# A change to a kernel

A Trainium2 kernel in raw Bass. Each change is traced through the code before it is run; then its result is given, and at the end why.

## The inputs

From the reference program:

~~~python
kernel_name = 'mk_conv_preact_d4_conv_nchw384_r4_98ae3f'
~~~

The reference program's inputs, by name, type and shape:

~~~text
x: float32 [16, 96, 16, 16]
L0_conv_row_a_logit: float32 [16]
L0_conv_row_U: float32 [16, 8]
L0_conv_row_V: float32 [16, 8]
L0_conv_row_Win: float32 [16, 96]
L0_conv_row_bin: float32 [16]
L0_conv_row_Wg: float32 [16, 96]
L0_conv_row_bg: float32 [16]
L0_conv_row_Wout: float32 [96, 16]
L0_conv_row_bout: float32 [96]
L0_conv_row_Wskip: float32 [96, 96]
L0_conv_row_bskip: float32 [96]
L0_conv_col_a_logit: float32 [16]
L0_conv_col_U: float32 [16, 8]
L0_conv_col_V: float32 [16, 8]
L0_conv_col_Win: float32 [16, 96]
L0_conv_col_bin: float32 [16]
L0_conv_col_Wg: float32 [16, 96]
L0_conv_col_bg: float32 [16]
L0_conv_col_Wout: float32 [96, 16]
L0_conv_col_bout: float32 [96]
L0_conv_col_Wskip: float32 [96, 96]
L0_conv_col_bskip: float32 [96]
L0_conv_g1_w: float32 [16, 96]
L0_conv_g1_b: float32 [16]
L0_conv_g2_w: float32 [96, 16]
L0_conv_g2_b: float32 [96]
L0_conv_norm_w: float32 [96]
L0_conv_norm_b: float32 [96]
L1_conv_conv_w: float32 [96, 192]
L1_conv_conv_b: float32 [96]
L1_conv_bn_gamma: float32 [96]
L1_conv_bn_beta: float32 [96]
L1_conv_bn_mean: float32 [96]
L1_conv_bn_var: float32 [96]
L2_conv_weight_coord: float32 [1, 4, 2]
L2_conv_radius: float32 [1, 4, 1, 1]
L2_conv_weights: float32 [1, 96, 4]
L3_conv_fft_filter: float32 [96, 8, 5]
L3_conv_w_in: float32 [96, 96]
L3_conv_w_dw: float32 [96, 1, 3, 3]
L3_conv_w_out: float32 [96, 48]
~~~

## The kernel

This version passes the check below. Parts that the changes do not touch are left out, as marked.

~~~python
import numpy as np
import concourse.bass as bass
from concourse import mybir
from contextlib import ExitStack
B, C, H, W = 16, 96, 16, 16
S, R, GR = 16, 8, 16
NP = 2
PAIRS = B // NP
PIX = H * W
N = NP * PIX
HALF = PIX // 2
LN = H * NP
K2, PAD2, NPT = 11, 5, 4
P8 = 8
NF = P8 * (P8 // 2 + 1)
# ... lines 16 to 31 stand in the diff
def weight_layout():
    cols, at = {}, 0
    for name, n in [("proj", 64), ("ln", GR + 1), ("group", C), ("ones", C), ("g1", GR), ("nw", 1), ("nb", 1), ("g1b", GR),
                    ("bin", 1), ("bg", 1), ("alog", 1), ("vt", 32), ("ut", 32), ("id32", 32), ("g2", C), ("g2b", 1),
                    ("skr", C), ("skc", C), ("halfid", C), ("dlhs", C), ("dbias", 4),
# ... lines 37 to 43 stand in the diff
def shape_constants():
    c = {}
    c["group"] = np.kron(np.eye(32), np.ones((3, 3))) / 6.0
    c["ones"] = np.full((C, C), 1.0 / C)
    c["halfid"] = 0.5 * np.eye(C)
# ... lines 49 to 54 stand in the diff
    c["dx"], c["dy"] = dx / PAD2, dy / PAD2
    c["bigx"] = np.where(np.abs(dx) <= PAD2, 0.0, BIG)
# ... lines 57 to 77 left out
    dft = np.zeros((P8, 2, P8, 2, 64))
# ... lines 79 to 84 left out
def build(nc, x, wts, out):
# ... lines 86 to 91 left out
    with ctx:
        def sb(name, shape):
            return ctx.enter_context(nc.sbuf_tensor(name, shape, F32))
# ... lines 95 to 97 left out
        def w(name, p0=0, p1=128):
            at, n = cols[name]
            return wt[p0:p1, at:at + n]
        x0, x1, x2, x3 = (sb(f"x{i}", [C, N]) for i in range(4))
        x2_late, x_out, x0v0 = sb("x2_late", [C, N]), sb("x_out", [C, N]), sb("x0v0", [C, N])
        v_hs = sb("v_hs", [128, N])
        v0 = v_hs[0:C, :]
        v1, v2, v3 = (sb(f"v{i}", [C, N]) for i in range(1, 4))
# ... lines 106 to 108 left out
        squares = sb("squares", [C, 4, NP, 2])
        moments = sb("moments", [C, 2, 4, NP])
# ... lines 111 to 116 stand in the diff
        gu_col = sb("gu_col", [32, N])
        gu_row = sb("gu_row", [32, N])
# ... lines 119 to 122 left out
        h1 = sb("h1", [GR, N])
        tanh_gate, d_half, gated = sb("tanh_gate", [C, N]), sb("d_half", [C, N]), sb("gated", [C, N])
# ... lines 125 to 136 stand in the diff
        dlhs = w("dlhs")
        dsum, dbias = sb("dsum", [C, C]), sb("dbias_half", [C, 1])
# ... lines 139 to 149 left out
        bank = [ctx.enter_context(nc.psum_tensor(f"bank{i}", [128, 512], F32)) for i in range(8)]
# ... lines 151 to 153 left out
        p_h, p_ssq = p_ln[:, 0:2 * NP * (GR + 1)].rearrange("p (a b) -> p a b", a=2 * NP), p_ln[:, 128:128 + 2 * NP]
        p_l1, p_h1, p_gate = bank[3], bank[3], bank[3]
        p_conv, p_xt = bank[4], bank[4]
# ... lines 157 to 169 stand in the diff
            if not isinstance(count, int) or count > 0:
                eng.wait_ge(s[name], count)
        def img(t, p0=0, p1=None):
            return t[p0:p1, :].rearrange("p (i h w) -> p i h w", i=NP, h=H)
        block = ctx.enter_context(nc.Block())
        @block.sync
        def _(sp):
            sp.dma_start(wt[:, :], wts).then_inc(s["weights_in"], 16)
            sp.dma_start(x0[:, :], x[:, 0:N]).then_inc(s["x_loaded"], 16)
            after(sp, "setup_dve", SETUP_DVE_STRIP)
            for m in range(2):
                for half in range(2):
                    first = strip[m * S:(m + 1) * S, :, :]
                    rows = bass.AP(tensor=first.tensor, offset=first.offset + (15 - half) * S,
# ... lines 184 to 196 stand in the diff
                    sp.dma_start(seq[:, 1, :, :].rearrange("p a n -> p (a n)"),
                                 gu_col[S:2 * S, :].rearrange("s (b n) -> s b n", b=8)).then_inc(s["seq_loaded"], 16)
                    after(sp, "gu_row_done", now)
                    sp.dma_start(seq[:, 0, :, :].rearrange("p a n -> p (a n)"),
                                 gu_row[0:S, :].rearrange("s (b n) -> s b n", b=8)).then_inc(s["seq_loaded"], 16)
# ... lines 202 to 207 stand in the diff
                                 ).then_inc(s["hs_loaded"], 16)
                    back = v_hs[C + S:128, :].rearrange("s (i b n) -> s i b n", i=NP, b=8)
# ... lines 210 to 218 stand in the diff
                step(k, FILL)
            for k in range(PAIRS - 1, STEPS):
                step(k, k)
            sp.wait_ge(s["stored"], 16 * PAIRS)
        @block.tensor
        def _(pe):
            mm = nc.tensor.matmul
            pe.wait_ge(s["weights_in"], 16)
            mm(bank[0][0:32, 0:32], w("vt", 0, 16), w("ut", 0, 16), start=True, stop=True).then_inc(s["setup_pe"], 1)
            mm(bank[1][0:32, 0:32], w("ut", 0, 16), w("vt", 0, 16), start=True, stop=True).then_inc(s["setup_pe"], 1)
# ... lines 229 to 237 left out
            mm(bank[2][0:C, 0:GR], w("ones", 0, C), gn1[:, :], start=True, stop=True).then_inc(s["setup_pe"], 1)
            mm(bank[3][:, 0:GR], w("nb", 0, C).broadcast_to([C, 128]), w("g1", 0, C), start=True, stop=True).then_inc(s["setup_pe"], 1)
            mm(bank[4][:, 0:C], w("expand", 0, NF), w("filt", 0, NF), start=True, stop=True).then_inc(s["setup_pe"], 1)
# ... lines 241 to 251 stand in the diff
                            last = mm(p_conv[:, co * NP * C:(co + 1) * NP * C],
                                      bumps[:, n, q:q + P8, :].rearrange("p a b -> p (a b)"),
# ... lines 254 to 279 stand in the diff
                    for c in range(2 * NP):
                        mm(p_h[:, c, :], v0[:, c * HALF:(c + 1) * HALF], w("ln", 0, C), start=True, stop=True)
                    after(pe, "v0sq_done", j + 1)
                    for c in range(2 * NP):
# ... lines 284 to 291 stand in the diff
                        for i in range(NP):
                            at = i * PIX + ci * HALF
# ... lines 294 to 310 stand in the diff
                    mm(p_l1[0:C, :], w("w2", 0, C), max_all[:, :], start=False, stop=True).then_inc(s["l1_done"], 1)
                if l0:
# ... lines 313 to 317 left out
                    for m in range(2):
                        for mo in range(2):
                            for ci in range(2):
                                lhs = toep[:, m, ci, mo * 128:(mo + 1) * 128]
                                if m == 0:
                                    dst = p_toep[:, mo * LN:(mo + 1) * LN]
                                else:
# ... lines 325 to 340 stand in the diff
                    if l1:
                        after(pe, "gelu1_done", k)
                    for c in range(2 * NP):
                        last = nc.tensor.transpose(p_h1[0:GR, c * HALF:(c + 1) * HALF], h1_pix[:, c, :], w("ident"))
# ... lines 345 to 360 stand in the diff
                   stats[:, a:b, :, :].rearrange("p a i (f t) -> p (a i f) t", f=2)[:, :, 1], start=True, stop=True)
                mm(p_gn[0:C, n:2 * n], w("group", 0, C), halves[:, a:b, :, :].rearrange("p a i f -> p (a i f)"),
                   start=True, stop=True).then_inc(s[event], 1)
# ... lines 364 to 370 left out
        def _(act):
            f = nc.scalar.activation
            act.wait_ge(s["weights_in"], 16)
            f(sig_a[:, 0:1], w("alog", 0, 32), ACT.Tanh, scale=0.5).then_inc(s["setup_act"], 1)
# ... lines 375 to 390 stand in the diff
                    f(tanh_g[:, :].rearrange(hiw, i=NP, w=W), img(p_proj, 32, 64), ACT.Tanh, bias=w("bg", 0, 32),
                      scale=0.5)
                    f(u_half[:, :].rearrange(hiw, i=NP, w=W), img(p_proj, 0, 32), ACT.Identity, bias=w("bin", 0, 32)
                      ).then_inc(s["proj_read"], 1)
# ... lines 395 to 405 stand in the diff
                    after(act, "seq_loaded", 32 * j)
# ... lines 407 to 417 stand in the diff
                    after(act, "x2_done", j)
                    f(gelu1[:, :], p_l1[0:C, :], ACT.Gelu, bias=bnb[:, :], scale=bns[:, :]).then_inc(s["gelu1_done"], 1)
                if l0:
# ... lines 421 to 423 left out
                    f(hs[:, :], p_toep[:, 0:4 * LN], ACT.Copy
                      ).then_inc(s["hs_read"], 1)
# ... lines 426 to 461 stand in the diff
                step(k, FILL)
            for k in range(PAIRS, STEPS):
                step(k, k)
# ... lines 465 to 471 stand in the diff
            pool.wait_ge(s["setup_pool"], 2)
            tt(bnr[:, :], bnv[:, :], w("mhalf", 0, C)[:, 0:1], ALU.pow).then_inc(s["setup_pool"], 1)
            pool.wait_ge(s["lines_loaded"], 64)
            for m in range(2):
                for half in range(2):
# ... lines 477 to 521 stand in the diff
                step(k, k)
            with pool.Fori(FILL, PAIRS) as k:
# ... lines 524 to 527 left out
        def _(dve):
            tt, ts, stt = nc.vector.tensor_tensor, nc.vector.tensor_scalar, nc.vector.scalar_tensor_tensor
# ... lines 530 to 613 left out
            def group_variance(a, b, events, n):
                m = (b - a) * NP
                dve.wait_ge(s[events[0]], n)
                nc.vector.tensor_reduce(moments[:, :, a:b, :], p_gn[0:C, 0:4 * m].rearrange(
                    "p (q a i f) -> p q a i f", q=2, a=b - a, i=NP), AX.X, ALU.add).then_inc(s[events[1]], 1)
                dve.wait_ge(s[events[1]], n)
                tt(msq[:, a:b, :], moments[:, 0, a:b, :], moments[:, 0, a:b, :], ALU.mult).then_inc(s[events[2]], 1)
                dve.wait_ge(s[events[2]], n)
                q = "p a i -> p (a i)"
                stt(gvar[:, a:b, :].rearrange(q), moments[:, 1, a:b, :].rearrange(q), GN_EPS,
                    msq[:, a:b, :].rearrange(q), ALU.add, ALU.subtract).then_inc(s[events[3]], 1)
            def normalise(st):
                for i in range(NP):
                    at = slice(i * PIX, (i + 1) * PIX)
                    last = ts(vs[st][:, at], xs[st][:, at], moments[:, 0, st, i:i + 1], rstd[:, st, i:i + 1],
# ... lines 629 to 635 stand in the diff
                        if st == 0:
                            dve.wait_ge(s["x_loaded"], 16 * (k + 1))
                        elif st == 1:
                            dve.wait_ge(s["x1_done"], k)
# ... lines 640 to 645 stand in the diff
                    after(dve, "x2_late_done", j + 1)
                    after(dve, "x_out_done", j)
# ... lines 648 to 718 stand in the diff
                    after(dve, "h1_pix_done", j)
                    tt(h_scaled[:, :, :], p_h[:, :, 0:GR], ln_rstd[:, :].unsqueeze(2).broadcast_to([128, 2 * NP, GR]),
                       ALU.mult).then_inc(s["h_scaled_done"], 1)
# ... lines 722 to 770 stand in the diff
                step(k, FILL)
            for k in range(PAIRS, STEPS):
                step(k, k)
def packed_weights(a):
    cols, n = weight_layout()
    wt = np.zeros((128, n), np.float32)
    def put(name, value, p0=0, c0=0):
        value = np.asarray(value)
        if value.ndim == 1:
            value = value[:, None]
        at = cols[name][0] + c0
        wt[p0:p0 + value.shape[0], at:at + value.shape[1]] = value
    for name, value in shape_constants().items():
# ... lines 784 to 816 left out
    taps = a["L3_conv_w_dw"].reshape(C, 9)
# ... lines 818 to 835 left out
~~~

## The check

Each version is built for the chip and then run in the instruction-level simulator with its race detector on. The run must end, and the outputs must be finite and agree with the reference within bounds. A version can fail by a data race, a semaphore race, a deadlock, NaN or inf, wrong values, a read of memory that it has not written, or a refusal by the build. The simulator fills memory that was never written with NaN and refuses most reads of bytes that still belong to an earlier tile.

## Change 1, to the kernel above

~~~diff
--- before.py
+++ after.py
@@ -16,16 +16,18 @@
 HID2 = C // 2
 MID = 64
 CP = MID + HID2
-HP = H + 2
-ROWS = NP * HP - 2
+WP = W + 2
+HP = H + 1
+ROWS = NP * HP - 1
 WIN = 3 * P8
 BIG = 1e30
 GN_EPS, LN_EPS, BN_EPS = 1e-5, 1e-6, 1e-5
-STEPS = PAIRS + 3
-FILL = 4
+STEPS = PAIRS + 4
+XW_DVE, XW_POOL = (0, 1), (2, 3)
+FILL = 5
 SETUP_DVE_A, SETUP_DVE_STRIP, SETUP_DVE_GN1, SETUP_DVE_ALL = 3, 14, 15, 38
 def active(step):
-    return (step < PAIRS, 1 <= step < PAIRS + 1, 2 <= step < PAIRS + 2, 3 <= step < STEPS, 3 <= step < STEPS)
+    return tuple(age <= step < PAIRS + age for age in (0, 1, 2, 3, 3, 4))
 def gn_range(step):
     on = [b for b, there in enumerate(active(step)[:3]) if there]
     return (on[0], on[-1] + 1) if on else None
@@ -37,7 +39,7 @@
                     ("w1", C), ("w2", C), ("cb", 1), ("gamma", 1), ("beta", 1), ("mean", 1), ("var", 1),
                     ("wc", 2 * NPT), ("rad", NPT), ("dx", W), ("bigx", W), ("dy", WIN), ("oney", WIN), ("wb", NPT * C),
                     ("win3", C), ("wout3", C), ("wdw", 9), ("filt", C), ("expand", 128), ("dft", 128), ("idft", 128),
-                    ("ident", 128), ("mhalf", 16)]:
+                    ("ident", 128), ("mhalf", 16), ("mone", 16)]:
         cols[name] = (at, n)
         at += n
     return cols, at
@@ -49,6 +51,7 @@
     c["id32"] = np.eye(32)
     c["ident"] = np.eye(128)
     c["mhalf"] = np.full((128, 16), -0.5)
+    c["mone"] = np.full((128, 16), -1.0)
     yl, xi = np.divmod(np.arange(128), W)
     xo, q = np.arange(W), np.arange(-P8, 2 * P8)
     dx, dy = xi[:, None] - xo[None], yl[:, None] - q[None]
@@ -111,6 +114,7 @@
         msq = sb("msq", [C, 4, NP])
         gvar = sb("gvar", [C, 4, NP])
         rstd = sb("rstd", [C, 4, NP])
+        neg_mean, shift = sb("neg_mean", [C, 4, NP]), sb("shift", [C, 4, NP])
         v0sq = sb("v0sq", [C, N])
         tanh_g, u_half = sb("tanh_g", [32, N]), sb("u_half", [32, N])
         ln_msq, ln_var, ln_rstd = (sb(n, [128, 2 * NP]) for n in ("ln_msq", "ln_var", "ln_rstd"))
@@ -125,12 +129,14 @@
         max_v1, max_v2, max_h, max_all = (sb(f"max{i}", [C, N]) for i in range(4))
         gelu1 = sb("gelu1", [C, N])
         bumps = sb("bumps", [128, NPT, WIN, W])
+        x_pix = sb("x_pix", [128, 2 * NP, C])
         xw = sb("xw", [128, NPT, 2, NP, C])
         y_pix = sb("y_pix", [128, 2, NP, C])
         t_pix = sb("t_pix", [128, 2 * NP, C])
         filt = sb("filt_spec", [128, C])
         spec = sb("spec", [128, 2 * NP, CP])
-        tpad = sb("tpad", [CP, NP, HP, HP])
+        tpad = sb("tpad", [CP, NP * HP + 1, WP])
+        tap_a, tap_b, two_taps = (sb(n, [CP, ROWS, W]) for n in ("tap_a", "tap_b", "two_taps"))
         conv = sb("conv", [CP, ROWS, W])
         gelu3, prod3 = sb("gelu3", [CP, N]), sb("prod3", [CP, N])
         gn1, hbias = sb("gn1", [C, GR]), sb("hbias", [128, GR])
@@ -157,13 +163,16 @@
         p_back, p_spec = bank[5], bank[5]
         p_t, p_inv = bank[6], bank[6]
         p_out = bank[7]
-        names = """weights_in x_loaded gn_stats gn_sq gn_e2 gn_group gn_moments gn_msq gn_var gn_rstd v_ready
-        gn3_stats gn3_sq gn3_e2 gn3_group gn3_moments gn3_msq gn3_var gn3_rstd v3_ready
+        names = """weights_in x_loaded gn_stats gn_sq gn_e2 gn_group gn_moments gn_msq gn_var gn_neg gn_rstd gn_shift
+        gn3_stats gn3_sq gn3_e2 gn3_group gn3_moments gn3_msq gn3_var gn3_neg gn3_rstd gn3_shift
+        v0_ready v12_ready v3_ready
         proj_done v0sq_done ssq_done proj_read gu_done gu_row_done seq_loaded toep_done hs_read hs_loaded hs_ready
-        ln_msq_done ln_var_done ln_rstd_done h_scaled_done h_in_done h1_pix_done h1_back_done h1_done gate_done tanh_gate_done d_done d_read gated_done x0v0_done x1_done
+        ln_msq_done ln_var_done ln_rstd_done h_scaled_done h_in_done h1_pix_done h1_back_done h1_done gate_done
+        tanh_gate_done d_done d_read gated_done x0v0_done x1_done
         vert1_done vert2_done horiz_done max_done l1_done gelu1_done x2_done x2_late_done
-        xt_done xw_done conv2_done y_pix_done back_done x3_done
-        t_done t_pix_done spec_done spec_ready inv_done tpad_done tap_done gelu3_done prod3_done out_done x_out_done stored
+        xt_done x_pix_done xw_done xw_pool_done conv2_done y_pix_done back_done x3_done
+        t_done t_pix_done spec_done spec_ready inv_done tpad_done taps_ab_done two_taps_done tap_done
+        gelu3_done prod3_done out_done x_out_done stored
         setup_pe setup_dve setup_act setup_pool lines_loaded toep_ready""".split()
         s = {n: sem(n) for n in names}
         def after(eng, name, count):
@@ -184,13 +193,13 @@
                                    ap=[list(first.ap[0]), [-2 * S, 8], [1, 256]])
                     sp.dma_start(lines[:, m, half, :], rows).then_inc(s["lines_loaded"], 16)
             def step(k, first):
-                l0, l3 = first < PAIRS, first >= 3
+                l0, l3b = first < PAIRS, first >= 4
                 value = (lambda v: v) if isinstance(k, int) else sp.snap
                 now = value(k + 1)
                 if l0 and first + 1 < PAIRS:
                     x_next = value((k + 1) * N)
-                if l3:
-                    done3, stored_at = value(k - 2), value((k - 3) * N)
+                if l3b:
+                    done3, stored_at = value(k - 3), value((k - 4) * N)
                 if l0:
                     after(sp, "gu_done", now)
                     after(sp, "toep_done", k)
@@ -202,6 +211,10 @@
                     if first + 1 < PAIRS:
                         after(sp, "x0v0_done", now)
                         sp.dma_start(x0[:, :], x[:, bass.ds(x_next, N)]).then_inc(s["x_loaded"], 16)
+                if l3b:
+                    after(sp, "x_out_done", done3)
+                    sp.dma_start(out[:, bass.ds(stored_at, N)], x_out[:, :]).then_inc(s["stored"], 16)
+                if l0:
                     after(sp, "d_done", k)
                     after(sp, "hs_read", now)
                     sp.dma_start(hs_row[C:C + S, :].rearrange("s (b n) -> s b n", b=8), hs[:, 0:2 * LN]
@@ -210,9 +223,6 @@
                     for i in range(NP):
                         at = 2 * LN + i * 2 * W
                         sp.dma_start(back[:, i, :, :], hs[:, at:at + 2 * W]).then_inc(s["hs_loaded"], 16)
-                if l3:
-                    after(sp, "x_out_done", done3)
-                    sp.dma_start(out[:, bass.ds(stored_at, N)], x_out[:, :]).then_inc(s["stored"], 16)
             for k in range(FILL):
                 step(k, k)
             with sp.Fori(FILL, PAIRS - 1) as k:
@@ -241,11 +251,17 @@
             after(pe, "setup_dve", SETUP_DVE_ALL)
             after(pe, "setup_pool", 3)
             def step(k, first):
-                l0, l1, l2a, l2b, l3 = active(first)
+                l0, l1, l2a, l2b, l3a, l3b = active(first)
                 gn = gn_range(first)
+                if gn:
+                    a, b = gn
+                    after(pe, "gn3_moments", k - 3)
+                    after(pe, "gn_e2", k + 1)
+                    gn_product(a, b, "gn_group")
                 if l2b:
                     j = k - 3
                     after(pe, "xw_done", j + 1)
+                    after(pe, "xw_pool_done", j + 1)
                     for co in range(2):
                         for i, (n, ci) in enumerate([(n, ci) for n in range(NPT) for ci in range(2)]):
                             q = P8 * (1 + co - ci)
@@ -254,26 +270,9 @@
                                       xw[:, n, ci, :, :].rearrange("p a b -> p (a b)"),
                                       start=i == 0, stop=i == 2 * NPT - 1)
                     last.then_inc(s["conv2_done"], 1)
-                if gn:
-                    a, b = gn
-                    after(pe, "gn3_moments", k - 3)
-                    after(pe, "gn_e2", k + 1)
-                    gn_product(a, b, "gn_group")
-                if l2b:
-                    after(pe, "spec_ready", k - 3)
-                    after(pe, "y_pix_done", k - 2)
-                    for i in range(NP):
-                        for co in range(2):
-                            at = i * PIX + co * HALF
-                            last = nc.tensor.transpose(p_back[0:C, at:at + HALF], y_pix[:, co, i, :], w("ident"))
-                    last.then_inc(s["back_done"], 1)
-                if l3:
-                    after(pe, "gn_moments", k + 1 if gn else PAIRS + 2)
-                    after(pe, "gn3_e2", k - 2)
-                    gn_product(3, 4, "gn3_group")
-                if l0:
-                    j = k
-                    after(pe, "v_ready", k + 1)
+                if l0:
+                    j = k
+                    after(pe, "v0_ready", j + 1)
                     after(pe, "d_read", j)
                     mm(p_proj[0:64, :], w("proj", 0, C), v0, start=True, stop=True).then_inc(s["proj_done"], 1)
                     after(pe, "hs_read", j)
@@ -284,8 +283,16 @@
                         last = mm(p_ssq[:, c:c + 1], v0sq[:, c * HALF:(c + 1) * HALF], w("ones", 0, C)[:, 0:1],
                                   start=True, stop=True)
                     last.then_inc(s["ssq_done"], 1)
+                if l2b:
+                    after(pe, "spec_ready", k - 3)
+                    after(pe, "y_pix_done", k - 2)
+                    for i in range(NP):
+                        for co in range(2):
+                            at = i * PIX + co * HALF
+                            last = nc.tensor.transpose(p_back[0:C, at:at + HALF], y_pix[:, co, i, :], w("ident"))
+                    last.then_inc(s["back_done"], 1)
                 if l2a:
-                    after(pe, "v_ready", k + 1)
+                    after(pe, "v12_ready", k + 1)
                     if l2b:
                         after(pe, "y_pix_done", k - 2)
                     for ci in range(2):
@@ -294,17 +301,15 @@
                             o = (ci * NP + i) * C
                             last = nc.tensor.transpose(p_xt[:, o:o + C], v2[:, at:at + HALF], w("ident", 0, C)[:, 0:C])
                     last.then_inc(s["xt_done"], 1)
-                if l3:
-                    j = k - 3
-                    after(pe, "v3_ready", j + 1)
-                    after(pe, "tpad_done", j)
-                    for c in range(2 * NP):
-                        last = mm(p_t[:, c * C:(c + 1) * C], v3[:, c * HALF:(c + 1) * HALF], w("win3", 0, C),
-                                  start=True, stop=True)
-                    last.then_inc(s["t_done"], 1)
+                if l3b:
+                    j = k - 4
+                    after(pe, "prod3_done", j + 1)
+                    after(pe, "x_out_done", j)
+                    mm(p_out[0:C, :], w("wout3", MID, CP), prod3[MID:CP, :], start=True, stop=True
+                       ).then_inc(s["out_done"], 1)
                 if l1:
                     j = k - 1
-                    after(pe, "v_ready", k + 1)
+                    after(pe, "v12_ready", k + 1)
                     after(pe, "tanh_gate_done", j + 1)
                     mm(p_l1[0:C, :], w12[:, :], v1[:, :], start=True, stop=False)
                     after(pe, "max_done", j + 1)
@@ -325,16 +330,17 @@
                                     dst = p_toep[:, 2 * LN:4 * LN].rearrange("p (i a w) -> p a i w", i=NP, a=2)[:, mo]
                                 last = mm(dst, lhs, seq[:, m, ci, :], start=ci == 0, stop=ci == 1)
                     last.then_inc(s["toep_done"], 1)
-                if l3:
+                if l3a:
                     j = k - 3
-                    after(pe, "t_pix_done", j + 1)
-                    after(pe, "x3_done", j + 1)
-                    mm(p_spec[:, 0:2 * NP * C], w("dft"), t_pix[:, :, :].rearrange("p a b -> p (a b)"),
-                       start=True, stop=True).then_inc(s["spec_done"], 1)
-                    after(pe, "spec_ready", j + 1)
+                    after(pe, "gn_moments", k + 1 if gn else PAIRS + 2)
+                    after(pe, "gn3_e2", j + 1)
+                    gn_product(3, 4, "gn3_group")
+                    after(pe, "v3_ready", j + 1)
+                    after(pe, "tpad_done", j)
                     for c in range(2 * NP):
-                        last = mm(p_inv[0:CP, c * HALF:(c + 1) * HALF], spec[:, c, :], w("idft"), start=True, stop=True)
-                    last.then_inc(s["inv_done"], 1)
+                        last = mm(p_t[:, c * C:(c + 1) * C], v3[:, c * HALF:(c + 1) * HALF], w("win3", 0, C),
+                                  start=True, stop=True)
+                    last.then_inc(s["t_done"], 1)
                 if l0:
                     j = k
                     after(pe, "h1_pix_done", j + 1)
@@ -345,16 +351,24 @@
                     last.then_inc(s["h1_back_done"], 1)
                     after(pe, "h1_done", j + 1)
                     mm(p_gate[0:C, :], w("g2", 0, GR), h1[:, :], start=True, stop=True).then_inc(s["gate_done"], 1)
+                if l3a:
+                    j = k - 3
+                    after(pe, "t_pix_done", j + 1)
+                    after(pe, "x3_done", j + 1)
+                    mm(p_spec[:, 0:2 * NP * C], w("dft"), t_pix[:, :, :].rearrange("p a b -> p (a b)"),
+                       start=True, stop=True).then_inc(s["spec_done"], 1)
+                if l0:
+                    j = k
                     after(pe, "hs_ready", j + 1)
                     after(pe, "hs_loaded", 48 * (j + 1))
                     after(pe, "proj_read", j + 1)
                     mm(p_d[0:C, :], dlhs, v_hs[:, :], start=True, stop=True).then_inc(s["d_done"], 1)
-                if l3:
+                if l3a:
                     j = k - 3
-                    after(pe, "prod3_done", j + 1)
-                    after(pe, "x_out_done", j)
-                    mm(p_out[0:C, :], w("wout3", MID, CP), prod3[MID:CP, :], start=True, stop=True
-                       ).then_inc(s["out_done"], 1)
+                    after(pe, "spec_ready", j + 1)
+                    for c in range(2 * NP):
+                        last = mm(p_inv[0:CP, c * HALF:(c + 1) * HALF], spec[:, c, :], w("idft"), start=True, stop=True)
+                    last.then_inc(s["inv_done"], 1)
             def gn_product(a, b, event):
                 n = (b - a) * NP * 2
                 mm(p_gn[0:C, 0:n], w("group", 0, C),
@@ -375,16 +389,33 @@
             after(act, "setup_dve", SETUP_DVE_ALL)
             after(act, "setup_pool", 3)
             def step(k, first):
-                l0, l1, l2a, l2b, l3 = active(first)
+                l0, l1, l2a, l2b, l3a, l3b = active(first)
+                if l3b:
+                    j = k - 4
+                    after(act, "tpad_done", j + 1)
+                    after(act, "two_taps_done", j)
+                    taps = w("wdw", 0, CP)
+                    f(tap_a[:, :, :], tpad[:, 0:ROWS, 0:W], ACT.Copy, scale=taps[:, 0:1])
+                    f(tap_b[:, :, :], tpad[:, 0:ROWS, 1:1 + W], ACT.Copy, scale=taps[:, 1:2]
+                      ).then_inc(s["taps_ab_done"], 1)
+                if l0:
+                    j = k
+                    after(act, "gn_shift", k + 1)
+                    after(act, "d_done", j)
+                    after(act, "x0v0_done", j)
+                    after(act, "ssq_done", j)
+                    for i in range(NP):
+                        at = slice(i * PIX, (i + 1) * PIX)
+                        last = f(v0[:, at], x0[:, at], ACT.Identity, bias=shift[:, 0, i:i + 1], scale=rstd[:, 0, i:i + 1])
+                    last.then_inc(s["v0_ready"], 1)
+                    after(act, "v0_ready", j + 1)
+                    f(v0sq[:, :], v0, ACT.Square).then_inc(s["v0sq_done"], 1)
                 if l2b:
                     after(act, "conv2_done", k - 2)
                     f(y_pix[:, :, :, :].rearrange("p a b c -> p (a b c)"), p_conv[:, 0:2 * NP * C], ACT.Copy
                       ).then_inc(s["y_pix_done"], 1)
                 if l0:
                     j = k
-                    after(act, "v_ready", k + 1)
-                    after(act, "ssq_done", j)
-                    f(v0sq[:, :], v0, ACT.Square).then_inc(s["v0sq_done"], 1)
                     after(act, "proj_done", j + 1)
                     after(act, "gu_done", j)
                     hiw = "p (h i w) -> p i h w"
@@ -395,11 +426,11 @@
                     after(act, "ssq_done", j + 1)
                     after(act, "ln_var_done", j)
                     f(ln_msq[:, :], p_h[:, :, GR], ACT.Square).then_inc(s["ln_msq_done"], 1)
-                if l3:
-                    j = k - 3
-                    after(act, "t_done", j + 1)
-                    f(t_pix[:, :, :].rearrange("p a b -> p (a b)"), p_t[:, 0:2 * NP * C], ACT.Copy
-                      ).then_inc(s["t_pix_done"], 1)
+                if l2a:
+                    after(act, "xt_done", k - 1)
+                    after(act, "xw_pool_done", k - 2)
+                    f(x_pix[:, :, :].rearrange("p a b -> p (a b)"), p_xt[:, 0:2 * NP * C], ACT.Copy
+                      ).then_inc(s["x_pix_done"], 1)
                 if l0:
                     j = k
                     after(act, "gu_done", j + 1)
@@ -407,11 +438,14 @@
                     f(gu_row[0:S, :].rearrange("p (w i h) -> p i h w", i=NP, h=H),
                       gu_col[0:S, :].rearrange("p (h i w) -> p i h w", i=NP, w=W), ACT.Copy
                       ).then_inc(s["gu_row_done"], 1)
-                if l2a:
-                    if l2b:
-                        after(act, "x3_done", k - 2)
-                    after(act, "x2_done", k - 1)
-                    f(x2_late[:, :], x2[:, :], ACT.Copy).then_inc(s["x2_late_done"], 1)
+                if l3b:
+                    j = k - 4
+                    after(act, "tap_done", 7 * (j + 1))
+                    after(act, "prod3_done", j)
+                    g = img(gelu3, MID, CP)
+                    for i in range(NP):
+                        last = f(g[:, i, :, :], conv[0:HID2, i * HP:i * HP + H, :], ACT.Gelu)
+                    last.then_inc(s["gelu3_done"], 1)
                 if l1:
                     j = k - 1
                     after(act, "l1_done", j + 1)
@@ -426,36 +460,40 @@
                     after(act, "h_in_done", j + 1)
                     after(act, "h1_back_done", j)
                     f(h1_pix[:, :, :], h_in[:, :, :], ACT.Gelu).then_inc(s["h1_pix_done"], 1)
+                if l2a:
+                    if l2b:
+                        after(act, "x3_done", k - 2)
+                    after(act, "x2_done", k - 1)
+                    f(x2_late[:, :], x2[:, :], ACT.Copy).then_inc(s["x2_late_done"], 1)
+                if l0:
+                    j = k
                     after(act, "h1_back_done", j + 1)
                     after(act, "gate_done", j)
                     f(h1[:, :], p_h1[0:GR, :], ACT.Copy).then_inc(s["h1_done"], 1)
-                if l3:
+                if l3a:
                     j = k - 3
-                    after(act, "inv_done", j + 1)
-                    after(act, "tap_done", 9 * j)
-                    f(tpad[:, :, 1:1 + H, 1:1 + W], img(p_inv, 0, CP), ACT.Copy).then_inc(s["tpad_done"], 1)
-                if l0:
-                    j = k
+                    after(act, "t_done", j + 1)
+                    f(t_pix[:, :, :].rearrange("p a b -> p (a b)"), p_t[:, 0:2 * NP * C], ACT.Copy
+                      ).then_inc(s["t_pix_done"], 1)
+                if l0:
+                    j = k
+                    after(act, "gate_done", j + 1)
+                    after(act, "gated_done", j)
+                    f(tanh_gate[:, :], p_gate[0:C, :], ACT.Tanh, bias=w("g2b", 0, C), scale=0.5
+                      ).then_inc(s["tanh_gate_done"], 1)
                     after(act, "hs_loaded", 48 * (j + 1))
                     after(act, "d_done", j)
                     f(v_hs[C:C + S, :].rearrange("p (i h w) -> p i h w", i=NP, h=H),
                       hs_row[C:C + S, :].rearrange("p (w i h) -> p i h w", i=NP, h=H), ACT.Copy
                       ).then_inc(s["hs_ready"], 1)
-                    after(act, "gate_done", j + 1)
-                    after(act, "gated_done", j)
-                    f(tanh_gate[:, :], p_gate[0:C, :], ACT.Tanh, bias=w("g2b", 0, C), scale=0.5
-                      ).then_inc(s["tanh_gate_done"], 1)
                     after(act, "d_done", j + 1)
                     f(d_half[:, :], p_d[0:C, :], ACT.Identity, bias=dbias[:, :]).then_inc(s["d_read"], 1)
-                if l3:
+                if l3a:
                     j = k - 3
-                    after(act, "tap_done", 9 * (j + 1))
-                    after(act, "prod3_done", j)
-                    valid = conv[0:HID2, :, :]
-                    g = img(gelu3, MID, CP)
-                    for i in range(NP):
-                        last = f(g[:, i, :, :], valid[:, i * HP:i * HP + H, :], ACT.Gelu)
-                    last.then_inc(s["gelu3_done"], 1)
+                    after(act, "inv_done", j + 1)
+                    after(act, "tap_done", 7 * j)
+                    f(tpad[:, 1:1 + NP * HP, 1:1 + W].rearrange("p (i h) w -> p i h w", i=NP)[:, :, 0:H, :],
+                      img(p_inv, 0, CP), ACT.Copy).then_inc(s["tpad_done"], 1)
             for k in range(FILL):
                 step(k, k)
             with act.Fori(FILL, PAIRS) as k:
@@ -465,7 +503,7 @@
         @block.gpsimd
         def _(pool):
             tt = nc.gpsimd.tensor_tensor
-            nc.gpsimd.memset(tpad[:, :, :, :], 0.0)
+            nc.gpsimd.memset(tpad[:, :, :], 0.0)
             nc.gpsimd.memset(spec[:, :, HID2:MID], 0.0).then_inc(s["setup_pool"], 1)
             pool.wait_ge(s["weights_in"], 16)
             nc.gpsimd.tensor_scalar(bnv[:, :], w("var", 0, C), BN_EPS, None, ALU.add).then_inc(s["setup_pool"], 1)
@@ -477,45 +515,68 @@
                     last = nc.gpsimd.tensor_copy(toep[:, m, half, :].rearrange("p (a s b) -> p a s b", a=2, b=8),
                                                  lines[:, m, half, :].rearrange("p (b a s) -> p a s b", a=2, b=8))
             last.then_inc(s["toep_ready"], 1)
+            def norm_factors(a, b, moments_done, neg, var, powered, shifted, n, free):
+                q = "p a i -> p (a i)"
+                m = (b - a) * NP
+                pool.wait_ge(s[moments_done], n)
+                free()
+                tt(neg_mean[:, a:b, :].rearrange(q), moments[:, 0, a:b, :].rearrange(q), w("mone", 0, C)[:, 0:m],
+                   ALU.mult).then_inc(s[neg], 1)
+                pool.wait_ge(s[var], n)
+                tt(rstd[:, a:b, :].rearrange(q), gvar[:, a:b, :].rearrange(q), w("mhalf", 0, C)[:, 0:m], ALU.pow
+                   ).then_inc(s[powered], 1)
+                pool.wait_ge(s[neg], n)
+                pool.wait_ge(s[powered], n)
+                tt(shift[:, a:b, :].rearrange(q), neg_mean[:, a:b, :].rearrange(q), rstd[:, a:b, :].rearrange(q),
+                   ALU.mult).then_inc(s[shifted], 1)
             def step(k, first):
-                l0, l1, l2a, l2b, l3 = active(first)
+                l0, l1, l2a, l2b, l3a, l3b = active(first)
                 gn = gn_range(first)
                 if gn:
-                    a, b = gn
-                    after(pool, "gn_var", k + 1)
-                    after(pool, "v_ready", k)
-                    tt(rstd[:, a:b, :], gvar[:, a:b, :],
-                       w("mhalf", 0, C)[:, 0:(b - a) * NP].rearrange("p (a b) -> p a b", b=NP), ALU.pow
-                       ).then_inc(s["gn_rstd"], 1)
-                if l3:
-                    after(pool, "gn3_var", k - 2)
-                    after(pool, "v3_ready", k - 3)
-                    tt(rstd[:, 3, :], gvar[:, 3, :], w("mhalf", 0, C)[:, 0:NP], ALU.pow).then_inc(s["gn3_rstd"], 1)
-                if l0:
-                    j = k
-                    after(pool, "v_ready", k + 1)
+                    def free():
+                        after(pool, "v12_ready", k - 1 if first > PAIRS else k)
+                        after(pool, "v0_ready", min(k, PAIRS) if isinstance(k, int) else k)
+                    norm_factors(*gn, "gn_moments", "gn_neg", "gn_var", "gn_rstd", "gn_shift", k + 1, free)
+                if l3b:
+                    j = k - 4
+                    after(pool, "taps_ab_done", j + 1)
+                    after(pool, "tap_done", 7 * j)
+                    tt(two_taps[:, :, :], tap_a[:, :, :], tap_b[:, :, :], ALU.add).then_inc(s["two_taps_done"], 1)
+                if l0:
+                    j = k
+                    after(pool, "v0_ready", j + 1)
                     after(pool, "x1_done", j)
                     tt(x0v0[:, :], x0[:, :], v0, ALU.add).then_inc(s["x0v0_done"], 1)
-                if l0:
-                    j = k
                     after(pool, "ln_var_done", j + 1)
                     after(pool, "h_scaled_done", j)
                     tt(ln_rstd[:, :], ln_var[:, :], w("mhalf")[:, 0:2 * NP], ALU.pow
                        ).then_inc(s["ln_rstd_done"], 1)
+                if l2a:
+                    j = k - 2
+                    after(pool, "x_pix_done", j + 1)
+                    after(pool, "conv2_done", j)
+                    for n in XW_POOL:
+                        last = tt(xw[:, n, :, :, :].rearrange("p a b c -> p (a b) c"), x_pix[:, :, :],
+                                  w("wb")[:, n * C:(n + 1) * C].unsqueeze(1).broadcast_to([128, 2 * NP, C]), ALU.mult)
+                    last.then_inc(s["xw_pool_done"], 1)
                 if l1:
                     j = k - 1
                     after(pool, "gelu1_done", j + 1)
                     after(pool, "x1_done", j + 1)
                     if l2a:
-                        after(pool, "v_ready", k + 1)
+                        after(pool, "v12_ready", k + 1)
                         after(pool, "x2_late_done", k - 1)
                     tt(x2[:, :], x1[:, :], gelu1[:, :], ALU.add).then_inc(s["x2_done"], 1)
+                if l3a:
+                    j = k - 3
+                    norm_factors(3, 4, "gn3_moments", "gn3_neg", "gn3_var", "gn3_rstd", "gn3_shift", j + 1,
+                                 lambda: after(pool, "v3_ready", j))
                 if l0:
                     j = k
                     after(pool, "gated_done", j + 1)
                     after(pool, "x0v0_done", j + 1)
                     if l1:
-                        after(pool, "v_ready", k + 1)
+                        after(pool, "v12_ready", k + 1)
                         after(pool, "x2_done", k)
                     tt(x1[:, :], x0v0[:, :], gated[:, :], ALU.add).then_inc(s["x1_done"], 1)
             for k in range(FILL):
@@ -629,7 +690,7 @@
                               ALU.subtract, ALU.mult)
                 return last
             def step(k, first):
-                l0, l1, l2a, l2b, l3 = active(first)
+                l0, l1, l2a, l2b, l3a, l3b = active(first)
                 gn = gn_range(first)
                 if gn:
                     def ready(st):
@@ -640,6 +701,89 @@
                         else:
                             dve.wait_ge(s["x2_done"], k - 1)
                     statistics(*gn, ready, ("gn_stats", "gn_sq", "gn_e2"), k + 1)
+                    group_variance(*gn, ("gn_group", "gn_moments", "gn_msq", "gn_var"), k + 1)
+                def taps3(first_tap, last_tap):
+                    j = k - 4
+                    taps = w("wdw", 0, CP)
+                    for t in range(first_tap, last_tap):
+                        src = tpad[:, t // 3:t // 3 + ROWS, t % 3:t % 3 + W]
+                        so_far = two_taps if t == 2 else conv
+                        if t > 2:
+                            after(dve, "tap_done", 7 * j + t - 2)
+                        stt(conv[:, :, :], src, taps[:, t:t + 1], so_far[:, :, :], ALU.mult, ALU.add
+                            ).then_inc(s["tap_done"], 1)
+                if l3b:
+                    j = k - 4
+                    after(dve, "tpad_done", j + 1)
+                    after(dve, "two_taps_done", j + 1)
+                    after(dve, "gelu3_done", j)
+                    after(dve, "prod3_done", j)
+                    taps3(2, 5)
+                if l1 or l2a:
+                    after(dve, "gn_rstd", k + 1)
+                    if l1:
+                        after(dve, "l1_done", k - 1)
+                        after(dve, "horiz_done", k - 1)
+                    if l2a:
+                        after(dve, "xt_done", k - 2)
+                    for st in range(1 if l1 else 2, 3 if l2a else 2):
+                        last = normalise(st)
+                    last.then_inc(s["v12_ready"], 1)
+                if l3b:
+                    taps3(5, 9)
+                if l0:
+                    j = k
+                    after(dve, "proj_read", j + 1)
+                    after(dve, "gu_row_done", j)
+                    after(dve, "seq_loaded", 32 * j)
+                    stt(gu_col[:, :], tanh_g[:, :], 1.0, u_half[:, :], ALU.add, ALU.mult).then_inc(s["gu_done"], 1)
+                    after(dve, "ssq_done", j + 1)
+                    after(dve, "ln_msq_done", j + 1)
+                    after(dve, "ln_rstd_done", j)
+                    stt(ln_var[:, :], p_ssq, LN_EPS, ln_msq[:, :], ALU.add, ALU.subtract
+                        ).then_inc(s["ln_var_done"], 1)
+                if l2a:
+                    j = k - 2
+                    after(dve, "x_pix_done", j + 1)
+                    after(dve, "conv2_done", j)
+                    for n in XW_DVE:
+                        last = tt(xw[:, n, :, :, :].rearrange("p a b c -> p (a b) c"), x_pix[:, :, :],
+                                  w("wb")[:, n * C:(n + 1) * C].unsqueeze(1).broadcast_to([128, 2 * NP, C]), ALU.mult)
+                    last.then_inc(s["xw_done"], 1)
+                if l1:
+                    j = k - 1
+                    v, m1, m2, m = img(v1), img(max_v1), img(max_v2), img(max_h)
+                    after(dve, "v12_ready", k + 1)
+                    after(dve, "max_done", j)
+                    tt(m1[:, :, 0:H - 2, :], v[:, :, 0:H - 2, :], v[:, :, 2:H, :], ALU.max)
+                    tt(m1[:, :, H - 2:H, :], v[:, :, H - 2:H, :], v[:, :, 0:2, :], ALU.max).then_inc(s["vert1_done"], 1)
+                    tt(m[:, :, :, 2:W - 2], v[:, :, :, 0:W - 4], v[:, :, :, 4:W], ALU.max)
+                    tt(m[:, :, :, 0:2], v[:, :, :, W - 2:W], v[:, :, :, 2:4], ALU.max)
+                    tt(m[:, :, :, W - 2:W], v[:, :, :, W - 4:W - 2], v[:, :, :, 0:2], ALU.max
+                       ).then_inc(s["horiz_done"], 1)
+                    after(dve, "vert1_done", j + 1)
+                    tt(m2[:, :, 2:H, :], m1[:, :, 2:H, :], m1[:, :, 0:H - 2, :], ALU.max)
+                    tt(m2[:, :, 0:2, :], m1[:, :, 0:2, :], m1[:, :, H - 2:H, :], ALU.max).then_inc(s["vert2_done"], 1)
+                if l3b:
+                    j = k - 4
+                    after(dve, "gelu3_done", j + 1)
+                    after(dve, "tap_done", 7 * (j + 1))
+                    after(dve, "out_done", j)
+                    g, p = img(gelu3, MID, CP), img(prod3, MID, CP)
+                    for i in range(NP):
+                        last = tt(p[:, i, :, :], g[:, i, :, :], conv[MID:CP, i * HP:i * HP + H, :], ALU.mult)
+                    last.then_inc(s["prod3_done"], 1)
+                if l1:
+                    j = k - 1
+                    after(dve, "vert2_done", j + 1)
+                    after(dve, "horiz_done", j + 1)
+                    after(dve, "l1_done", j)
+                    tt(max_all[:, :], max_v2[:, :], max_h[:, :], ALU.max).then_inc(s["max_done"], 1)
+                if l3b:
+                    j = k - 4
+                    after(dve, "out_done", j + 1)
+                    after(dve, "stored", 16 * j)
+                    tt(x_out[:, :], x3[:, :], p_out[0:C, :], ALU.add).then_inc(s["x_out_done"], 1)
                 if l2b:
                     j = k - 3
                     after(dve, "back_done", j + 1)
@@ -648,71 +792,6 @@
                     tt(x3[:, :], x2_late[:, :], p_back[0:C, :], ALU.add).then_inc(s["x3_done"], 1)
                     statistics(3, 4, lambda st: dve.wait_ge(s["x3_done"], j + 1),
                                ("gn3_stats", "gn3_sq", "gn3_e2"), j + 1)
-                if gn:
-                    group_variance(*gn, ("gn_group", "gn_moments", "gn_msq", "gn_var"), k + 1)
-                if l3:
-                    group_variance(3, 4, ("gn3_group", "gn3_moments", "gn3_msq", "gn3_var"), k - 2)
-                if gn:
-                    after(dve, "gn_rstd", k + 1)
-                    if l0:
-                        after(dve, "d_done", k)
-                        after(dve, "x0v0_done", k)
-                        after(dve, "v0sq_done", k)
-                    if l1:
-                        after(dve, "l1_done", k - 1)
-                        after(dve, "horiz_done", k - 1)
-                    if l2a:
-                        after(dve, "xt_done", k - 2)
-                    for st in range(*gn):
-                        last = normalise(st)
-                    last.then_inc(s["v_ready"], 1)
-                if l3:
-                    j = k - 3
-                    after(dve, "gn3_rstd", j + 1)
-                    after(dve, "t_done", j)
-                    normalise(3).then_inc(s["v3_ready"], 1)
-                if l0:
-                    j = k
-                    after(dve, "proj_read", j + 1)
-                    after(dve, "gu_row_done", j)
-                    after(dve, "seq_loaded", 32 * j)
-                    stt(gu_col[:, :], tanh_g[:, :], 1.0, u_half[:, :], ALU.add, ALU.mult).then_inc(s["gu_done"], 1)
-                if l1:
-                    j = k - 1
-                    v, m1, m2, m = img(v1), img(max_v1), img(max_v2), img(max_h)
-                    after(dve, "v_ready", k + 1)
-                    after(dve, "max_done", j)
-                    tt(m1[:, :, 0:H - 2, :], v[:, :, 0:H - 2, :], v[:, :, 2:H, :], ALU.max)
-                    tt(m1[:, :, H - 2:H, :], v[:, :, H - 2:H, :], v[:, :, 0:2, :], ALU.max).then_inc(s["vert1_done"], 1)
-                    after(dve, "vert1_done", j + 1)
-                    tt(m2[:, :, 2:H, :], m1[:, :, 2:H, :], m1[:, :, 0:H - 2, :], ALU.max)
-                    tt(m2[:, :, 0:2, :], m1[:, :, 0:2, :], m1[:, :, H - 2:H, :], ALU.max).then_inc(s["vert2_done"], 1)
-                    tt(m[:, :, :, 2:W - 2], v[:, :, :, 0:W - 4], v[:, :, :, 4:W], ALU.max)
-                    tt(m[:, :, :, 0:2], v[:, :, :, W - 2:W], v[:, :, :, 2:4], ALU.max)
-                    tt(m[:, :, :, W - 2:W], v[:, :, :, W - 4:W - 2], v[:, :, :, 0:2], ALU.max
-                       ).then_inc(s["horiz_done"], 1)
-                if l2a:
-                    j = k - 2
-                    after(dve, "xt_done", j + 1)
-                    after(dve, "conv2_done", j)
-                    for n in range(NPT):
-                        last = tt(xw[:, n, :, :, :].rearrange("p a b c -> p (a b) c"),
-                                  p_xt[:, 0:2 * NP * C].rearrange("p (a c) -> p a c", c=C),
-                                  w("wb")[:, n * C:(n + 1) * C].unsqueeze(1).broadcast_to([128, 2 * NP, C]), ALU.mult)
-                    last.then_inc(s["xw_done"], 1)
-                if l0:
-                    j = k
-                    after(dve, "ssq_done", j + 1)
-                    after(dve, "ln_msq_done", j + 1)
-                    after(dve, "ln_rstd_done", j)
-                    stt(ln_var[:, :], p_ssq, LN_EPS, ln_msq[:, :], ALU.add, ALU.subtract
-                        ).then_inc(s["ln_var_done"], 1)
-                if l1:
-                    j = k - 1
-                    after(dve, "vert2_done", j + 1)
-                    after(dve, "horiz_done", j + 1)
-                    after(dve, "l1_done", j)
-                    tt(max_all[:, :], max_v2[:, :], max_h[:, :], ALU.max).then_inc(s["max_done"], 1)
                 if l0:
                     j = k
                     after(dve, "ln_rstd_done", j + 1)
@@ -722,49 +801,25 @@
                     after(dve, "h_scaled_done", j + 1)
                     tt(h_in[:, :, :], h_scaled[:, :, :], hbias[:, :].unsqueeze(1).broadcast_to([128, 2 * NP, GR]),
                        ALU.add).then_inc(s["h_in_done"], 1)
-                if l3:
+                if l3a:
                     j = k - 3
+                    group_variance(3, 4, ("gn3_group", "gn3_moments", "gn3_msq", "gn3_var"), j + 1)
+                    after(dve, "gn3_rstd", j + 1)
+                    after(dve, "t_done", j)
+                    normalise(3).then_inc(s["v3_ready"], 1)
                     after(dve, "spec_done", j + 1)
                     after(dve, "inv_done", j)
-                    halves_of = "p a (b c) -> p a b c"
                     z = bass.AP(tensor=spec[:, :, :].tensor, offset=spec[:, :, :].offset,
                                 ap=[list(spec[:, :, :].ap[0]), [CP, 2 * NP], [MID, 2], [1, HID2]])
                     tt(z, p_spec[:, 0:2 * NP * C].rearrange("p (a b c) -> p a b c", b=2, c=HID2),
                        filt[:, :].rearrange("p (b c) -> p b c", b=2).unsqueeze(1).broadcast_to([128, 2 * NP, 2, HID2]),
                        ALU.mult).then_inc(s["spec_ready"], 1)
-                if l3:
-                    j = k - 3
-                    after(dve, "tpad_done", j + 1)
-                    after(dve, "gelu3_done", j)
-                    after(dve, "prod3_done", j)
-                    rows = tpad[:, :, :, :].rearrange("p i h w -> p (i h) w")
-                    taps = w("wdw", 0, CP)
-                    for t in range(9):
-                        src = rows[:, t // 3:t // 3 + ROWS, t % 3:t % 3 + W]
-                        if t == 0:
-                            ts(conv[:, :, :], src, taps[:, t:t + 1], None, ALU.mult).then_inc(s["tap_done"], 1)
-                        else:
-                            after(dve, "tap_done", 9 * j + t)
-                            stt(conv[:, :, :], src, taps[:, t:t + 1], conv[:, :, :], ALU.mult, ALU.add
-                                ).then_inc(s["tap_done"], 1)
                 if l0:
                     j = k
                     after(dve, "tanh_gate_done", j + 1)
                     after(dve, "d_read", j + 1)
                     after(dve, "x1_done", j)
                     stt(gated[:, :], tanh_gate[:, :], 1.0, d_half[:, :], ALU.add, ALU.mult).then_inc(s["gated_done"], 1)
-                if l3:
-                    j = k - 3
-                    after(dve, "gelu3_done", j + 1)
-                    after(dve, "tap_done", 9 * (j + 1))
-                    after(dve, "out_done", j)
-                    g, p = img(gelu3, MID, CP), img(prod3, MID, CP)
-                    for i in range(NP):
-                        last = tt(p[:, i, :, :], g[:, i, :, :], conv[MID:CP, i * HP:i * HP + H, :], ALU.mult)
-                    last.then_inc(s["prod3_done"], 1)
-                    after(dve, "out_done", j + 1)
-                    after(dve, "stored", 16 * j)
-                    tt(x_out[:, :], x3[:, :], p_out[0:C, :], ALU.add).then_inc(s["x_out_done"], 1)
             for k in range(FILL):
                 step(k, k)
             with dve.Fori(FILL, PAIRS) as k:
~~~

### Trace

1. Hunks in order.
- Constants: HP=17, WP=18, ROWS=33, STEPS=12, FILL=5, and `active` becomes six ages (0,1,2,3,3,4).
- `weight_layout` and `shape_constants`: a new column block `mone`, 16 wide.
- Buffers: new `neg_mean`, `shift`, `x_pix`, `tap_a`, `tap_b`, `two_taps`; `tpad` is [112,35,18].
- Semaphores: `v_ready` is split into `v0_ready` and `v12_ready`; new `gn_neg`, `gn_shift`, `gn3_neg`, `gn3_shift`, `x_pix_done`, `xw_pool_done`, `taps_ab_done`, `two_taps_done`.
- Sync queue: the store moves earlier and belongs to age 4.
- Tensor queue: blocks reordered, `p_out` at age 4.
- Scalar queue: computes `v0`, `x_pix`, two taps.
- Pool: `norm_factors`, `two_taps`, half of `xw`.
- Vector: normalises stages 1 and 2 only in the main block; the taps are split and the order is changed.

2. Constants. With PAIRS=8, l0 covers steps 0..7, l1 1..8, l2a 2..9, l2b and l3a 3..10, l3b 4..11. STEPS=12 covers l3b, and FILL=5 is the first step at which all six are on. `gn_range` uses the first three, so it is on for steps 0..9, which is 10 trips. The tensor queue's `PAIRS + 2` = 10 agrees.

3. Padded image. Does any tap leave `tpad`? Rows: 2+33=35, equal to NP*HP+1=35. Columns: 2+16=18, equal to WP. The write `tpad[:, 1:1 + NP * HP, ...]` covers rows 1..34 and keeps the first 16 of each 17. The output rows of image 1 are 17..32, inside ROWS=33. The shared zero row serves both images, and `nc.gpsimd.memset(tpad[:, :, :], 0.0)` supplies it. Shapes are sound.

4. Semaphore `tap_done`. Vector taps are t=2..8, so 7 increments per trip. For t=3 the wait is 7j+1, after one increment; for t=8 it is 7j+6, after six. Scalar gelu3 waits 7(j+1). The scalar `tpad` write at step k waits `7 * j` with j=k-3, equal to the taps of step k's l3b trip (k-4), all seven of them. The counts match.

5. `x_pix` overwrite. The scalar write waits `xw_pool_done` k-2, but names no vector reader. Does something order it after the vector `xw` of step k-1? It also waits `xt_done` k-1, and the tensor queue passes `after(pe, "xw_done", j + 1)` with value k-2 in the conv2 block before those transposes. Step k-1's vector `xw` raises the count to k-2, so the overwrite is ordered through the tensor queue.

6. Bank 4. Conv2 of step k overwrites bytes that scalar `x_pix` read; `xw_done` follows `x_pix_done`, so that read is complete. The transposes wait `y_pix_done` k-2, the scalar read of the same step's conv2. Bank 3 runs l1, gelu1, h1, h1 copy, gate, tanh, each with its wait. Banks 5 and 6 have `spec_ready`, `x3_done`, `t_pix_done` and `tpad_done` between uses. No overlap is found.

7. New `v0_ready`. The scalar engine increments once at each l0 step: 1 at step 0, 8 after step 7. The tensor queue waits `j + 1` with j=k, and Pool's x0v0 the same. In `free`, the wait is `min(k, PAIRS)`: 0 at step 0, 7 at step 7, 8 at steps 8 and 9. These are all reachable.

8. New `v12_ready`. The only increment is on the vector queue:
`if l1 or l2a:` ... `last.then_inc(s["v12_ready"], 1)`.
At step 0, l1 and l2a are both false, so nothing is added. Step 1 adds one (value 1), step 2 gives 2, step 5 gives 5, step 9 gives 9. After step k the value is k. The old `v_ready` was under `if gn:`, which included step 0, so after step k it was k+1.

Do the waits use the new numbering? The vector maximum block says `after(dve, "v12_ready", k + 1)`: at step 1 it asks for 2, with 1 the most that can have been added. The tensor queue's l2a and l1 blocks and Pool's `x2` and `x1` blocks also ask for `k + 1`. All are one above what step k can supply.

9. Is there a second source of increments? Searching the printed lines for the name finds the name list, the waits above, `free` and that single `then_inc`. The left-out lines are untouched by the change and the name is new, so setup code there cannot name it. `after` applies the count unshifted: `eng.wait_ge(s[name], count)`. The offset is therefore not absorbed.

10. Which wait stalls first? At step 0, `free` calls `after(pool, "v12_ready", 0)`, which emits nothing because the count is an int not above 0. Step 0's Pool factors proceed, `gn_shift` reaches 1, and the scalar engine writes `v0`.

At step 1, `free` has first=1, not above PAIRS, so it waits `v12_ready` >= 1. Pool stops before writing `neg_mean` and before the power that raises `gn_rstd` to 2. The vector engine at step 1 reaches `after(dve, "gn_rstd", k + 1)`, waiting for 2, and stands in front of the only increment of `v12_ready`. Pool waits for vector, vector waits for Pool: a cycle.

11. Does another engine break it? The scalar engine's step 1 needs `gn_shift` 2, which Pool has not produced. The tensor queue stops at step 1's `v0_ready` 2. The sync queue waits on results of step 1. None adds to `v12_ready`. Even without Pool's wait, the vector queue would stop on its own `k + 1` wait at step 1, because it is in order and the missing increment comes only in step 2.

12. Could something fail before step 1? The build: `mone` has 16 columns and at most m=6 are used; the new Pool operands are all SBUF, as the Trainium skill's PSUM page requires of that engine; the step-0 reads of `gvar`, `moments`, `rstd` and `shift` follow their writers' semaphores. Scalar `ACT.Copy` with a per-partition scale pointer is described by the ScalarE page as an ordinary operand. Nothing earlier appears, though left-out lines cannot be checked.

13. Weighing. The counts of taps, padding, banks and `x_pix` close. The mismatch of `v12_ready` is certain on every schedule: step 1 can supply at most 1 while waiters need 2, and Pool's wait for 1 closes a cycle with vector's `gn_rstd` wait. The forecast is that the run stalls in step 1 and is reported as a deadlock.

Verdict before the run: it deadlocks (chance of passing: 3 in 100).

### Result

The version deadlocked.

~~~text
DeadlockException: Deadlock detected!
simulate(): machine quiescent with 7 timeline(s) still parked — deadlock:
  Core 0: DVE waits for PL, PL waits for DVE.
  The program has branches, so an instruction said to be still to come may never run.
  Core 0: DVE is stuck at I-1581 (TensorScalarPtr, kernel.py:689): gn_rstd (Sem110) is 1 and must be >= 2. PL I-1184 (TensorTensor, kernel.py:526) would add 1, but comes 2 instructions after I-1181, where PL is stuck; 6 more instructions would add to it.
  Core 0: PL is stuck at I-1181 (EventSemaphore, just before kernel.py:523): v12_ready (Sem123) is 0 and must be >= 1. DVE I-1582 (TensorScalarPtr, kernel.py:689) would add 1, but comes 1 instruction after I-1581, where DVE is stuck; 6 more instructions would add to it.
  Core 0: PE is stuck at I-237 (EventSemaphore, just before kernel.py:277): v0_ready (Sem122) is 1 and must be >= 2. ACT I-819 (Activation, kernel.py:409) would add 1, but comes 3 instructions after I-816, where ACT is stuck; 4 more instructions would add to it.
  Core 0: SP is stuck at I-70 (EventSemaphore, just before kernel.py:206): gu_done (Sem129) is 1 and must be >= 2. DVE I-1586 (TensorScalarPtr, kernel.py:739) would add 1, but comes 3 instructions after I-1581, where DVE is stuck; 4 more instructions would add to it.
  Core 0: ACT is stuck at I-816 (EventSemaphore, just before kernel.py:409): gn_shift (Sem111) is 1 and must be >= 2. PL I-1187 (TensorTensor, kernel.py:530) would add 1, but comes 4 instructions after I-1181, where PL is stuck; 6 more instructions would add to it.
~~~

## Trying a fix

Steps 8 and 10 of the trace found this. `v12_ready` (Sem123) stands at 0 because step 0 adds nothing; PL waits for 1 at I-1181, while DVE I-1582 would add it behind I-1581, parked on `gn_rstd` 2. A repair must lower `free` to `k - 1` and all five current-step waits to `k`.

~~~diff
--- before.py
+++ after.py
@@ -293,5 +293,5 @@
                     last.then_inc(s["back_done"], 1)
                 if l2a:
-                    after(pe, "v12_ready", k + 1)
+                    after(pe, "v12_ready", k)
                     if l2b:
                         after(pe, "y_pix_done", k - 2)
@@ -310,5 +310,5 @@
                 if l1:
                     j = k - 1
-                    after(pe, "v12_ready", k + 1)
+                    after(pe, "v12_ready", k)
                     after(pe, "tanh_gate_done", j + 1)
                     mm(p_l1[0:C, :], w12[:, :], v1[:, :], start=True, stop=False)
@@ -535,5 +535,5 @@
                 if gn:
                     def free():
-                        after(pool, "v12_ready", k - 1 if first > PAIRS else k)
+                        after(pool, "v12_ready", k - 1)
                         after(pool, "v0_ready", min(k, PAIRS) if isinstance(k, int) else k)
                     norm_factors(*gn, "gn_moments", "gn_neg", "gn_var", "gn_rstd", "gn_shift", k + 1, free)
@@ -565,5 +565,5 @@
                     after(pool, "x1_done", j + 1)
                     if l2a:
-                        after(pool, "v12_ready", k + 1)
+                        after(pool, "v12_ready", k)
                         after(pool, "x2_late_done", k - 1)
                     tt(x2[:, :], x1[:, :], gelu1[:, :], ALU.add).then_inc(s["x2_done"], 1)
@@ -577,5 +577,5 @@
                     after(pool, "x0v0_done", j + 1)
                     if l1:
-                        after(pool, "v12_ready", k + 1)
+                        after(pool, "v12_ready", k)
                         after(pool, "x2_done", k)
                     tt(x1[:, :], x0v0[:, :], gated[:, :], ALU.add).then_inc(s["x1_done"], 1)
@@ -754,5 +754,5 @@
                     j = k - 1
                     v, m1, m2, m = img(v1), img(max_v1), img(max_v2), img(max_h)
-                    after(dve, "v12_ready", k + 1)
+                    after(dve, "v12_ready", k)
                     after(dve, "max_done", j)
                     tt(m1[:, :, 0:H - 2, :], v[:, :, 0:H - 2, :], v[:, :, 2:H, :], ALU.max)
~~~

After step k the count is k for steps 1 to 9, so Pool's `k - 1` asks only for the previous step and the other waits for this step's normalisation. Step 9 keeps its wait for 8. The buffers stay guarded: `rstd` and `shift` are also held by `v0_ready`. The risk is a fault hidden behind step 1, in the reordered queues or left-out lines; tracing a full step and the tail finds no second cycle. Chance of passing: 82 in 100.

The patched version passed the check.

The run confirms that the six changed waits together let every step end with matching outputs; no run tested one alone, and the patched version was not run on a chip. The patch cures the fault and gives up no overlap. No printed `v12_ready` wait is left to mend. The forecast's "`rstd` and `shift` are also held by `v0_ready`" is true of stage 0 only: vector's reads of `rstd` for stages 1 and 2 are guarded by `v12_ready`. Its "A repair must lower" is too strong: one more increment of `v12_ready` at step 0 would also make every printed wait on it reachable (not run).

## Why change 1 failed

The deciding rule, from the code and the message, is that a wait cannot ask for more than the increments that can run before it supply. Before the change `v_ready` was raised under `if gn:`, step 0 included, so Pool's wait for k and the readers' waits for `k + 1` were exact.

A chip would hang too (not run): the Trainium skill's page on debugging hangs lists unsatisfiable semaphore waits as a cause.

The trace in hindsight. The forecast was right: step 8 found the wrong offset and step 10 decided the case. Step 11's parked waits match the message as well. One claim is false, though the verdict does not rest on it: step 2 calls step 5 (`FILL=5`) the first at which all six ages are on, but `l3b` is on from step 4, so all six are on at step 4 already. What steps 3 to 6 found of padding, `tap_done`, `x_pix` and the banks is borne out in the simulator by the patched version, which keeps those lines. Step 12 rested in part on left-out lines and said so. The second stall named in step 11, vector's own `k + 1` wait, is removed in the patched version.

To carry over. When one semaphore is split in two and the increments move under narrower conditions, recount the value after each step for each new name, and check every wait's offset from the first step where the increment is skipped onward.
